# A change to a kernel

A Trainium2 kernel in raw Bass for eight cores. Each change is traced through the code before it is run; then its result is given, and at the end why.

## The inputs

The reference program's inputs, by name, type and shape, before any split over the cores:

~~~text
L0_attn_x: float32 [32, 512, 256]
L0_attn_ln_w: float32 [256]
L0_attn_ln_b: float32 [256]
L0_attn_w_xproj: float32 [256, 192]
L0_attn_w_dt: float32 [64, 256]
L0_attn_b_dt: float32 [256]
L0_attn_A_log: float32 [256, 64]
L0_attn_Dp: float32 [256]
L0_attn_w_out: float32 [256, 256]
L0_ffn_Win: float32 [256, 64]
L0_ffn_bin_: float32 [64]
L0_ffn_W1: float32 [64, 16]
L0_ffn_b1: float32 [64, 16]
L0_ffn_W2: float32 [64, 16]
L0_ffn_b2: float32 [64]
L0_ffn_Wout: float32 [64, 256]
L0_ffn_bout: float32 [256]
~~~

## The kernel

This version passes the check below. Parts that the changes do not touch are left out, as marked.

~~~python
import concourse.bass as bass
from concourse import mybir
from contextlib import ExitStack
F32 = mybir.dt.float32
BF16 = mybir.dt.bfloat16
ALU = mybir.AluOpType
ACT = mybir.ActivationFunctionType
AX = mybir.AxisListType
class Signal:
    def __init__(self, handle, per_tile, tiles):
        self.handle, self.per_tile, self.tiles = handle, per_tile, tiles
class Step:
    setup = None
    def __init__(self, r):
        self.r = r
    def of(self, signal, tile, count=None):
        per = signal.per_tile
        value = min(per * (self.r + tile) + (per if count is None else count), per * signal.tiles)
        return (signal.handle, value) if value > 0 else (self.setup.handle, 1)
def build(nc, x, per_row, x_proj, dt_proj, out_proj, bout, out, NS, M, INNER):
    TOKENS, D = x.shape
    P = 128
    H2 = D // P
    RANK = dt_proj.shape[0] - 1
    SEQ = 512
    TILES = TOKENS // P
    TC = 64
    CHUNKS = TOKENS // TC
    SEQ_TILES = SEQ // P
    G = 4
    QD = P // G
    QT = TC // G
    PARTS = 3 * H2
    TERMS = 3 * PARTS
    W = TC + 1
    UNITS = 8
# ... lines 37 to 43 stand in the diff
    STATS_X, NORM_X, TURN_X, SCALE_X = 0, 2, 7, 8
# ... lines 45 to 51 stand in the diff
    LAST_Y, LAST_MIX, LAST_TILE = 4, 6, {7: (0, 1), 8: (2, 3), 10: (4, 5)}
    TURN_X1, COPY_X1, SUM_S, HIDDEN = 4, 4, 5, (5, 6, 7, 8)
    SUM_G, BIAS_G, SUM_F, ADD_X1 = (9, 10), 10, 12, 11
    assert H2 * NS == P and RANK + NS == P and H2 * M == P and UC * TC == 1024
    ctx = ExitStack()
    with ctx:
        def sb(name, shape, dt=F32):
            return ctx.enter_context(nc.sbuf_tensor(name, shape, dt))
        def sig(name, per_tile=1):
            return Signal(ctx.enter_context(nc.semaphore(name)), per_tile, TILES)
        delta_dram = nc.dram_tensor("delta_parts", (TILES, PARTS, P * P), BF16, kind="Internal").ap()
        dx_dram = nc.dram_tensor("dx_parts", (TILES, PARTS, P * P), BF16, kind="Internal").ap()
        b_dram = nc.dram_tensor("b_parts", (TILES, PARTS, P * P), BF16, kind="Internal").ap()
        a_dram = nc.dram_tensor("a_parts", (1, PARTS, P * P), BF16, kind="Internal").ap()
        state = sb("state", [P, 2, P, W])
        decay = sb("decay", [P, 4, UC, W])
        a_rows = sb("a_rows", [P, QD, P], BF16)
        b_rows = sb("b_rows", [P, 2, QT, P], BF16)
        delta_rows = sb("delta_rows", [P, 2, G, QD // 2, TC], BF16)
        dx_rows = sb("dx_rows", [P, 2, G, QT, P], BF16)
        c_cols = sb("c_cols", [P, 2, TC, 32])
        x_in = sb("x_in", [P, D])
        x_ln = sb("x_ln", [P, D])
# ... lines 75 to 90 left out
        y_tok = sb("y_tok", [P, P])
        z_t = sb("z_t", [P, H2, P])
        x_res = sb("x_res", [P, D])
        x1 = sb("x1", [P, D])
        x1_ln = sb("x1_ln", [P, D])
# ... lines 96 to 101 left out
        y_out = sb("y_out", [P, D])
# ... lines 103 to 105 left out
        wdt_sb = sb("wdt_sb", [RANK + 1, D])
        bout_sb = sb("bout_sb", [P, D])
# ... lines 108 to 111 left out
        def parts_of(packed, shapes):
# ... lines 113 to 116 left out
            assert at == packed.shape[1]
            return views
        per_row_sb = sb("per_row_sb", list(per_row.shape))
        A_log_sb, by_half, by_pair, b1w2, b2_bin = parts_of(
            per_row_sb, ((H2, NS), (3, H2), (3, NK), (2, INNER), (1, 2)))
        x_proj_sb = sb("x_proj_sb", list(x_proj.shape))
        wx_sb, = parts_of(x_proj_sb, ((H2, RANK + 2 * NS),))
        out_proj_sb = sb("out_proj_sb", list(out_proj.shape))
        wout_sb, win_sb, fout_sb = parts_of(out_proj_sb, ((H2, D), (H2, P), (1, D)))
        x_rec = sb("x_rec", [P, 1])
        minus_half = sb("minus_half", [P, 2])
        def ps(name, shape):
            return ctx.enter_context(nc.psum_tensor(name, shape, F32))
        exponent_ps = ps("exponent_ps", [P, 1024])
        input_ps = ps("input_ps", [P, 1024])
        y_ps = ps("y_ps", [P, 512])
        tr_ps = ps("tr_ps", [P, 512])
        proj_ps = ps("proj_ps", [P, 512])
# ... lines 135 to 149 stand in the diff
        c_placed = sig("c_placed", 4)
        y_summed = sig("y_summed", 2)
        y_copied = sig("y_copied", 2)
        y_turned = sig("y_turned", 2)
        z_made = sig("z_made", 2)
        b_written = sig("b_written", 64)
        delta_written = sig("delta_written", 32)
        dx_written = sig("dx_written", 64)
        delta_loaded = [sig(f"delta_loaded{h}", 128) for h in range(2)]
        rows_loaded = [sig(f"rows_loaded{k}", 128) for k in range(2)]
        x_loaded = sig("x_loaded", 16)
        stats_made = sig("stats_made", 5)
        rstd_made = sig("rstd_made")
        normed = sig("normed")
        root_placed = sig("root_placed")
        x_turned = sig("x_turned")
        x_scaled = sig("x_scaled", 4)
# ... lines 167 to 185 left out
        mixed = sig("mixed")
# ... lines 187 to 200 left out
        def is_chunk(c):
            return 0 <= c < CHUNKS
        def slot_before(st, k, s):
            if s > 0:
                return st, k, s - 1
            return (st, 0, UNITS - 1) if k else (Step(st.r - 1), 1, UNITS - 1)
        def first_chunk(st, k):
            return 2 * st.r + k + 1 == 0
        def first_input_ps(s):
            return exponent_ps if s % 2 == 0 else input_ps
        def last_chunk(st, k):
            return 2 * st.r + k == CHUNKS - 1
        def exponent_of(st, k, s):
            return input_ps if last_chunk(st, k) and s % 2 else exponent_ps
        def first_units(st, slot):
            return [u for u in range(UNITS) if st.r == -1 and FIRST_INPUTS[u] == slot]
        def y_slot(st, k, after):
            return UNITS * k + after if st.r < TILES or k == 0 else LAST_Y + after // 2
# ... lines 219 to 222 left out
        def post_of(st, tile):
            return post_ps if st.r + tile < TILES - 1 else input_ps[:, 512:]
        def x1_of(st, tile):
            return x1 if st.r + tile < TILES - 1 else x_in
        def run_finish(finish, st, slot):
# ... lines 228 to 230 left out
            for s in LAST_TILE.get(slot, ()) if st.r == TILES else ():
                finish(Step(TILES + 1), s)
        def run_steps(step):
            for i in range(-LEAD, TILES + LAG):
                step(Step(i))
# ... lines 236 to 240 left out
            return dram[:, g * 2 * QT * P:(g + 1) * 2 * QT * P].rearrange("r (q c) -> q r c", c=P)
        def normalise(eng, st, n, src, dst, signal, tile):
            eng.wait_ge(*st.of(signal, tile, 1))
            eng.tensor_scalar(dst[:, :], src[:, :], moments[:, n, 0:1], rstd[:, n, 1:2],
                              ALU.subtract, ALU.mult).then_inc(signal.handle, 1)
        OLD = LEAD - 1
        def softplus_rest_of_u(eng, st):
            eng.wait_ge(*st.of(u_made, OLD))
            eng.tensor_scalar(sp_c[:, :, :], sp_u[:, :, :], -1.0, None, ALU.add).then_inc(softplus_steps.handle, 1)
            eng.wait_ge(*st.of(softplus_steps, OLD, 1))
            eng.tensor_tensor(sp_c[:, :, :], sp_c[:, :, :], sp_e[:, :, :], ALU.subtract)\
               .then_inc(softplus_steps.handle, 1)
        def softplus_sum(eng, st):
            eng.wait_ge(*st.of(r_made, OLD))
            eng.wait_ge(*st.of(softplus_steps, OLD, 2))
            eng.tensor_tensor(sp_c[:, :, :], sp_c[:, :, :], sp_r[:, :, :], ALU.mult).then_inc(softplus_steps.handle, 1)
# ... lines 257 to 262 stand in the diff
            eng.tensor_tensor(sp_e[:, :, :], sp_t[:, :, :], xn_t[:, (st.r + OLD) % 2, :, :], ALU.mult)\
               .then_inc(softplus_steps.handle, 1)
        def rest_of_delta(eng, st):
            eng.wait_ge(*st.of(delta_cast, OLD))
            eng.wait_ge(*st.of(softplus_steps, OLD))
            eng.tensor_tensor(sp_t[:, :, :], sp_t[:, :, :], delta_parts[:, 0, :, :], ALU.subtract)\
               .then_inc(delta_rest.handle, 1)
            eng.wait_ge(*st.of(delta_rest, OLD, 1))
            eng.tensor_copy(delta_parts[:, 1, :, :], sp_t[:, :, :]).then_inc(delta_rest.handle, 1)
            eng.wait_ge(*st.of(delta_rest, OLD, 2))
            eng.tensor_tensor(delta_parts[:, 2, :, :], sp_t[:, :, :], delta_parts[:, 1, :, :], ALU.subtract)\
               .then_inc(delta_rest.handle, 1)
        def rest_of_dx(eng, st):
            eng.wait_ge(*st.of(dx_rest, OLD))
            eng.tensor_copy(dx_parts[:, :, 1, :], dx_tok[:, :, :]).then_inc(dx_last.handle, 1)
            eng.wait_ge(*st.of(dx_last, OLD, 1))
            eng.tensor_tensor(dx_parts[:, :, 2, :], dx_tok[:, :, :], dx_parts[:, :, 1, :], ALU.subtract)\
               .then_inc(dx_last.handle, 1)
        def first_of_all(st):
            return st.r + OLD == 0
        def dx_slot(st):
            return TURN_DX_FIRST if first_of_all(st) else TURN_DX
        def dx_in_psum():
            return proj_ps[:, 0:D].rearrange("p (h g q) -> p h q g", h=H2, g=G)
        def by_row_groups(tokens):
            return tokens.rearrange("p h (q g) -> p h q g", g=G)
        def b_in_psum():
            return proj_ps[:, P:P + NS]
        def both_blocks(a):
            return b_parts[:, a, :, :].rearrange("p h (b c) -> p (h b) c", c=NS)[:, 0:2 * H2:3, :]
        Step.setup = setup_done
        block = ctx.enter_context(nc.Block())
        @block.sync
# ... lines 296 to 305 stand in the diff
                    sp.dma_start(a_dram[:, 3 * h:3 * h + 3, :].rearrange("o a (p c) -> p (o a) c", c=P),
                                 a_parts[:, :, h, :]).then_inc(a_written.handle, 16)
            def load_a():
                sp.wait_ge(a_written.handle, 16 * H2)
                sp.wait_ge(a_rows_zeroed.handle, 1)
                for g in range(G):
                    sp.dma_start(a_rows[32 * g:32 * g + TERMS, :, :].rearrange("p q c -> p (q c)"),
                                 all_parts_thrice(a_dram[0, :, g * QD * P:(g + 1) * QD * P])
                                 ).then_inc(a_loaded.handle, 16)
            def load_delta(st, k, half):
                if not is_chunk(2 * st.r + k):
                    return
                sp.wait_ge(*st.of(exponent_filled, 0, 8 * (k - 1) + 4 * (half + 1)))
                for g in range(G):
                    lo = k * P * TC + (g * QD + half * (QD // 2)) * TC
                    sp.dma_start(delta_rows[32 * g:32 * g + TERMS, half, g, :, :].rearrange("p q t -> p (q t)"),
                                 every_part_thrice(delta_dram[st.r, :, lo:lo + QD // 2 * TC])
                                 ).then_inc(delta_loaded[half].handle, 16)
            def load_b(st, k):
                if not is_chunk(2 * st.r + 2 + k):
                    return
                sp.wait_ge(*st.of(b_written, 1))
                sp.wait_ge(*st.of(input_filled, 0, 8 * k + 8))
                for g in range(G):
                    lo = (2 * g + k) * QT * P
                    sp.dma_start(b_rows[32 * g:32 * g + TERMS, k, :, :].rearrange("p q c -> p (q c)"),
                                 every_part_thrice(b_dram[st.r + 1, :, lo:lo + QT * P])
                                 ).then_inc(rows_loaded[k].handle, 16)
            def load_dx(st, k):
                if not is_chunk(2 * st.r + 2 + k):
                    return
                sp.wait_ge(*st.of(dx_written, 1))
                sp.wait_ge(*st.of(input_filled, 0, 8 * k + 8))
                for g in range(G):
                    lo = (2 * g + k) * QT * P
                    sp.dma_start(dx_rows[32 * g:32 * g + TERMS, k, g, :, :].rearrange("p q c -> p (q c)"),
                                 all_parts_thrice(dx_dram[st.r + 1, :, lo:lo + QT * P])
                                 ).then_inc(rows_loaded[k].handle, 16)
            def write_b(st):
                sp.wait_ge(*st.of(b_last, 2))
                for g in range(G):
                    sp.dma_start(token_group(b_dram[st.r + 2], g),
                                 b_parts[g:P:G, :, :, :].rearrange("p a h c -> p (a h) c")
                                 ).then_inc(b_written.handle, 16)
            def write_delta(st):
                sp.wait_ge(*st.of(delta_rest, 2))
                for k in range(2):
                    sp.dma_start(
                        delta_dram[st.r + 2, :, k * P * TC:(k + 1) * P * TC].rearrange("r (p t) -> p r t", t=TC),
                        delta_parts[:, :, :, k * TC:(k + 1) * TC].rearrange("p a h t -> p (a h) t")
                    ).then_inc(delta_written.handle, 16)
            def write_dx(st):
                sp.wait_ge(*st.of(dx_last, 2))
                for g in range(G):
                    sp.dma_start(token_group(dx_dram[st.r + 2], g),
                                 dx_parts[g:P:G, :, :, :].rearrange("p h a c -> p (h a) c")
                                 ).then_inc(dx_written.handle, 16)
            def load_x(tile):
                sp.dma_start(x_in[:, :], x[tile * P:(tile + 1) * P, :]).then_inc(x_loaded.handle, 16)
            def next_x(st):
                sp.wait_ge(*st.of(normed, LEAD))
                load_x(st.r + LEAD + 1)
            def first_steps():
# ... lines 369 to 382 stand in the diff
                load_dx(Step(-1), 1)
                load_delta(Step(0), 0, 1)
                next_x(Step(-1))
# ... lines 386 to 391 stand in the diff
                load_b(st, 0)
                load_dx(st, 0)
                load_delta(st, 1, 1)
                if is_tile(r + LEAD + 1):
                    next_x(st)
                if is_tile(r - 1):
                    sp.wait_ge(*st.of(x1_steps, -2, 1))
# ... lines 399 to 415 stand in the diff
            for written in (out_stored, b_written, delta_written, dx_written):
                sp.wait_ge(written.handle, written.per_tile * TILES)
        @block.tensor
        def _(pe):
            mm = pe.matmul
            pe.wait_ge(setup_done.handle, 1)
            pe.wait_ge(weights_loaded.handle, 16 * WEIGHT_LOADS)
# ... lines 423 to 429 stand in the diff
                    pe.wait_ge(*st.of(delta_loaded[s // 4], 0, 64 * (k + 1)))
                for q in range(4 * s, 4 * s + 4):
                    last = mm(exponent_of(st, k, s)[:, (q % 4) * G * TC:(q % 4 + 1) * G * TC], a_rows[:, q, :],
                              delta_rows[:, s // 4, :, q % (QD // 2), :], start=True, stop=True)
                last.then_inc(exponent_filled.handle, 1)
            def scan_input(st, k, s):
                kn = (k + 1) % 2
                filled = first_input_ps(s) if first_chunk(st, k) else input_ps
                if first_chunk(st, k):
                    if s >= 2:
                        pe.wait_ge(first_placed[s % 2].handle, s // 2)
                else:
# ... lines 442 to 447 stand in the diff
                    q = 2 * s + n
                    last = mm(filled[:, n * 512:(n + 1) * 512], b_rows[:, kn, q, :],
                              dx_rows[:, kn, :, q, :], start=True, stop=True)
                last.then_inc(input_filled.handle, 1)
            def last_y_sum(st, part):
                units, channels = UNITS // LAST_Y_PARTS, P // LAST_Y_PARTS
                ch = slice(part * channels, (part + 1) * channels)
                pe.wait_ge(*st.of(c_placed, 0))
                pe.wait_ge(*st.of(decay_made, 0))
                pe.wait_ge(*st.of(scanned, 0, UNITS + (part + 1) * units))
                for q in range(QT):
                    for g in range(G):
                        t = QT * g + q
                        last = mm(input_ps[32 * g:32 * g + 32, ch], c_cols[:, 1, t, :], state[:, 1, ch, 1 + G * q + g],
                                  start=(q == 0), stop=(q == QT - 1))
                if part == LAST_Y_PARTS - 1:
                    last.then_inc(y_summed.handle, 1)
            def turn_y(st, k):
                pe.wait_ge(*st.of(y_copied, 0, k - 1))
                if k == 0:
                    pe.wait_ge(*st.of(t_taken, LEAD - 1))
                else:
                    pe.wait_ge(*st.of(x_scaled, LEAD))
                pe.transpose(tr_ps[:, 0:P], y_tok[:, :], ident[:, :]).then_inc(y_turned.handle, 1)
            def y_sum(st, k, s):
                kp = (k + 1) % 2
                if s == 0:
                    pe.wait_ge(*st.of(c_placed, 0, 2 * k))
                    pe.wait_ge(*st.of(y_copied, 0, k - 1))
                    pe.wait_ge(*st.of(scanned, 0, 8 * k))
                for n in range(2):
                    for g in range(G):
                        t = QT * g + 2 * s + n
                        last = mm(y_ps[32 * g:32 * g + 32, 0:P], c_cols[:, kp, t, :], state[:, kp, :, 1 + G * (2 * s + n) + g],
                                  start=(s == 0 and n == 0), stop=(s == UNITS - 1 and n == 1))
                if s == UNITS - 1:
                    last.then_inc(y_summed.handle, 1)
            def step(st):
# ... lines 486 to 491 stand in the diff
                    for s in range(UNITS):
                        if is_chunk(2 * r + k):
                            exponent(st, k, s)
                        before, kb, sb = slot_before(st, k, s)
                        if is_chunk(2 * before.r + kb - 1) and before.r < TILES:
                            y_sum(before, kb, sb)
                        for part in range(LAST_Y_PARTS):
                            if UNITS * (2 * r + k) + s == LAST_Y_SUM[part] + UNITS * (CHUNKS - 1):
                                last_y_sum(Step(TILES - 1), part)
                        if is_chunk(2 * before.r + kb + 1) and not first_chunk(before, kb):
                            scan_input(before, kb, sb)
                        for c in range(2):
                            if UNITS * k + s == y_slot(st, c, Y_TURN) and is_chunk(2 * r + c - 2):
                                turn_y(st, c)
                        for unit in first_units(st, UNITS * k + s):
                            scan_input(st, 1, unit)
                        prepare(st, UNITS * k + s)
                        run_finish(finish, st, UNITS * k + s)
            def prepare(st, slot):
                r = st.r
                if slot == TURN_X and is_tile(r + LEAD):
                    pe.wait_ge(*st.of(normed, LEAD))
                    pe.wait_ge(*st.of(root_placed, LEAD))
                    pe.wait_ge(*st.of(z_made, 0, -1))
# ... lines 516 to 532 left out
                if slot == SUM_DT and is_tile(r + LEAD):
                    pe.wait_ge(*st.of(proj_copied, LEAD, 1))
                    pe.wait_ge(*st.of(z_made, 0, 0))
                    for h in range(H2):
                        last = mm(tr_ps[:, h * P:(h + 1) * P], wdt_sb[:, h * P:(h + 1) * P], dtr_t[:, :],
# ... lines 538 to 546 left out
            def finish(st, slot):
                r = st.r
                for h in range(H2):
                    if slot == mix_slot(st, h) and is_tile(r - 1):
                        pe.wait_ge(*st.of(z_made, -1))
# ... lines 552 to 555 left out
                        last = mm(post_of(st, -1)[:, 0:D], z_t[:, h, :], wout_sb[:, h, :],
# ... lines 557 to 572 left out
                if slot in SUM_G:
                    part = NK // len(SUM_G)
                    at = SUM_G.index(slot) * part
                    pe.wait_ge(*st.of(hidden_made, -2))
                    for n in range(at, at + part):
                        half = n % 2
                        last = mm(post[half * M:(half + 1) * M, 2 * P:3 * P], w2_diag[:, n, :], hidden[:, n, :],
                                  start=(n < 2), stop=(n >= NK - 2))
                    if slot == SUM_G[-1]:
                        last.then_inc(g_summed.handle, 1)
                if slot == SUM_F:
                    pe.wait_ge(*st.of(g_made, -2))
                    mm(post[:, 0:D], g_t[:, :], fout_sb[:, 0, :], start=True, stop=True).then_inc(f_summed.handle, 1)
            run_steps(step)
        @block.scalar
        def _(act):
            act.preload_act_table_set("natural_log_exp_and_others")
            act.wait_ge(per_row_loaded.handle, 16)
            act.activation(a_exp[:, :, :], A_log_sb, ACT.Exp).then_inc(setup_act.handle, 1)
            act.wait_ge(setup_done.handle, 1)
            def place_input(st, k, s, filled):
# ... lines 594 to 603 stand in the diff
                    for s in range(UNITS):
                        if is_chunk(2 * r + k):
                            act.wait_ge(*st.of(exponent_filled, 0, 8 * k + s + 1))
                            act.wait_ge(*st.of(scanned, 0, 8 * k + s + 1 - 4))
                            act.activation(decay[:, s % 4, :, 1:W],
                                           exponent_of(st, k, s)[:, :].rearrange("p (d t) -> p d t", t=TC),
                                           ACT.Exp).then_inc(decay_made.handle, 1)
                        before, kb, sb = slot_before(st, k, s)
                        if is_chunk(2 * before.r + kb + 1) and not first_chunk(before, kb):
                            place_input(before, kb, sb, input_ps)
                        slot = UNITS * k + s
                        for unit in first_units(st, slot):
                            if unit % 2 == 0:
                                place_input(st, 1, unit, first_input_ps(unit))
                        if slot == TAKE_T and is_tile(r + LEAD):
                            act.wait_ge(*st.of(dt_summed, LEAD))
                            act.wait_ge(*st.of(delta_rest, LEAD - 1))
                            for to, f in ((sp_ln, ACT.Abs), (sp_t, ACT.Relu)):
                                act.activation(to[:, :, :], tr_ps[:, 0:D].rearrange("p (h t) -> p h t", h=H2), f)\
                                   .then_inc(t_taken.handle, 1)
                        if slot == EXP_T and is_tile(r + LEAD - 1):
                            act.wait_ge(*st.of(t_taken, LEAD - 1))
                            act.wait_ge(*st.of(dx_turned, LEAD - 2))
                            act.activation(sp_e[:, :, :], sp_ln[:, :, :], ACT.Exp, scale=-1.0)\
                               .then_inc(e_made.handle, 1)
                        if slot == SUM_U and is_tile(r + LEAD - 1):
                            act.wait_ge(*st.of(e_made, LEAD - 1))
                            act.activation(sp_u[:, :, :], sp_e[:, :, :], ACT.Identity, bias=1.0)\
                               .then_inc(u_made.handle, 1)
                        if slot == LN_U and is_tile(r + LEAD - 1):
                            act.wait_ge(*st.of(u_made, LEAD - 1))
                            act.activation(sp_ln[:, :, :], sp_u[:, :, :], ACT.Ln).then_inc(ln_made.handle, 1)
                        if slot == RECIP_U and is_tile(r + LEAD - 1):
# ... lines 637 to 646 stand in the diff
                act.wait_ge(c_zeroed.handle, 1)
                act.wait_ge(*st.of(y_summed, 0, k - 1))
                act.wait_ge(*st.of(proj_copied, 0))
                for h in range(H2):
                    rows = slice(h * NS, (h + 1) * NS)
                    dst = c_cols[rows, k, :, :].rearrange("p (g q) c -> p g (q c)", g=G)
                    act.activation(dst[:, :, h:h + 34 * (QT - 1) + 1:34],
                                   c_t[RANK:P, st.r % C_RING, k * TC:(k + 1) * TC].rearrange("p (q g) -> p g q", g=G),
                                   ACT.Copy).then_inc(c_placed.handle, 1)
            def prepare(st, slot):
                if is_tile(st.r + OLD):
                    if slot == (dx_slot(st) + 1 if first_of_all(st) else DELTA_FIRST):
                        act.wait_ge(*st.of(softplus_steps, OLD, 5))
                        act.wait_ge(*st.of(delta_written, OLD - 1))
                        act.activation(delta_parts[:, 0, :, :], sp_t[:, :, :], ACT.Copy).then_inc(delta_cast.handle, 1)
                    if slot == dx_slot(st):
                        act.wait_ge(*st.of(dx_turned, OLD))
                        act.wait_ge(*st.of(dx_written, OLD - 1))
                        act.activation(by_row_groups(dx_parts[:, :, 0, :]), dx_in_psum(), ACT.Copy)\
# ... lines 666 to 668 left out
                if slot == SCALE_X:
                    act.wait_ge(*st.of(x_turned, LEAD))
                    act.wait_ge(*st.of(softplus_steps, LEAD - 2))
                    act.wait_ge(*st.of(z_made, -1, 0))
# ... lines 673 to 676 left out
                    for h in range(H2):
                        act.activation(xd_t[:, (st.r + LEAD) % RING, h, :], tr_ps[:, h * P:(h + 1) * P],
                                       ACT.Copy, scale=by_half[:, 2, h:h + 1]).then_inc(x_scaled.handle, 1)
                if slot == PROJECT:
                    act.wait_ge(*st.of(projected, LEAD))
                    act.activation(dtr_t[0:RANK, :], proj_ps[0:RANK, 0:P], ACT.Copy).then_inc(proj_copied.handle, 1)
                    act.wait_ge(*st.of(c_placed, LEAD - C_RING))
                    act.activation(c_t[RANK:P, (st.r + LEAD) % C_RING, :], proj_ps[RANK:P, 0:P], ACT.Copy)\
                       .then_inc(proj_copied.handle, 1)
                    act.wait_ge(*st.of(b_written, LEAD - 1))
                    act.activation(both_blocks(0), b_in_psum().unsqueeze(1).broadcast_to([P, H2, NS]), ACT.Copy)\
                       .then_inc(b_cast.handle, 1)
                if slot == (B_MIDDLE if st.r >= 0 else PROJECT + 1):
                    act.wait_ge(*st.of(b_rest, LEAD))
                    act.activation(both_blocks(1), b_tok[:, :].unsqueeze(1).broadcast_to([P, H2, NS]), ACT.Copy)\
                       .then_inc(b_cast.handle, 1)
            def feed_forward(st, slot):
# ... lines 694 to 696 left out
                if slot == COPY_X1:
                    act.wait_ge(*st.of(x1_turned, -2))
                    act.activation(x1_t[:, :, :], post[:, 0:D].rearrange("p (h t) -> p h t", h=H2), ACT.Copy)\
# ... lines 700 to 706 left out
                part = NK // len(HIDDEN)
                at = HIDDEN.index(slot) * part
                act.wait_ge(ffn_biased.handle, 1)
# ... lines 710 to 712 left out
                for n in range(at, at + part):
# ... lines 714 to 717 left out
        def _(dve):
# ... lines 719 to 735 left out
            def split_a():
                dve.wait_ge(setup_act.handle, 1)
                rest = a_exp[:, :, :]
                then(dve.tensor_scalar(rest, rest, -1.0, None, ALU.mult))
                for a in range(3):
                    for h in range(H2):
                        part = a_parts[:, a, h, h * NS:(h + 1) * NS]
                        then(dve.tensor_copy(part, a_exp[:, h, :]))
                        if a < 2:
                            then(dve.tensor_tensor(a_exp[:, h, :], a_exp[:, h, :], part, ALU.subtract))
                dve.engine_nop().then_inc(a_split.handle, 1)
            def ffn_constants():
                then = made(ffn_setup)
                then(dve.tensor_scalar(hidden_bias[:, :], by_pair[:, 0, :], b2_bin[:, 0, 1:2], None, ALU.mult))
                then(dve.tensor_tensor(hidden_bias[:, :], hidden_bias[:, :], by_pair[:, 1, :], ALU.add))
                then(dve.tensor_copy(g_bias[0:M, :], b2_bin[0:M, 0, 0:1]))
                dve.engine_nop().then_inc(ffn_biased.handle, 1)
            def step(st):
# ... lines 754 to 768 stand in the diff
                            dve.tensor_tensor_scan(stretch, decay[:, s % 4, :, :].rearrange("p d t -> p (d t)"),
                                                   stretch, 0.0, ALU.mult, ALU.add).then_inc(scanned.handle, 1)
                        for c in range(2):
                            if UNITS * k + s == y_slot(st, c, Y_TURN + 1) and is_chunk(2 * r + c - 2):
# ... lines 773 to 786 stand in the diff
                                first_input_ps(s)[:, :].rearrange("p (t d) -> p d t", t=2 * G)
                                ).then_inc(first_placed[1].handle, 1)
            def make_z(st, k):
                dve.wait_ge(*st.of(y_turned, 0, k - 1))
                dve.wait_ge(*st.of(mixed, -2))
                tokens = slice(k * TC, (k + 1) * TC)
                dve.tensor_tensor(z_t[:, :, tokens].rearrange("p h (q g) -> p h q g", g=G),
                                  tr_ps[:, 0:P].rearrange("p (g q h) -> p h q g", g=G, h=H2),
                                  xd_t[:, (st.r - 1) % RING, :, tokens].rearrange("p h (q g) -> p h q g", g=G),
                                  ALU.add).then_inc(z_made.handle, 1)
            def prepare(st, slot):
                r = st.r
                if r == -LEAD and slot == NORM_X + 1:
                    split_a()
                for unit in first_units(st, slot):
                    if unit % 2:
                        place_first(unit)
                if r < 0 and is_tile(r + OLD):
                    if slot == LN_U:
# ... lines 806 to 811 stand in the diff
                    dve.tensor_tensor(by_row_groups(dx_tok[:, :, :]), dx_in_psum(), by_row_groups(dx_parts[:, :, 0, :]),
                                      ALU.subtract).then_inc(dx_rest.handle, 1)
                    if first_of_all(st):
                        rest_of_dx(dve, st)
                        rest_of_delta(dve, st)
                if not is_tile(r + LEAD):
                    return
                if slot == STATS_X:
                    dve.wait_ge(*st.of(x_loaded, LEAD))
                    dve.bn_stats(stats[:, 0, :], x_in[:, :]).then_inc(stats_made.handle, 1)
                    dve.wait_ge(*st.of(stats_made, LEAD, 1))
                    dve.bn_aggr(moments[:, 0, :], stats[:, 0, :]).then_inc(stats_made.handle, 1)
                    dve.wait_ge(*st.of(stats_made, LEAD, 2))
                    dve.tensor_scalar(rstd[:, 0, 0:1], moments[:, 0, 1:2], EPS, None, ALU.add)\
                       .then_inc(stats_made.handle, 1)
# ... lines 827 to 831 left out
                if slot == NORM_X:
                    dve.wait_ge(*st.of(rstd_made, LEAD))
                    dve.wait_ge(*st.of(x_turned, LEAD - 1))
                    dve.scalar_tensor_tensor(x_ln[:, :], x_in[:, :], moments[:, 0, 0:1],
                                             rstd[:, 1, 0:1].broadcast_to([P, D]), ALU.subtract, ALU.mult)\
# ... lines 837 to 847 left out
            def finish(st, slot):
                r = st.r
                if slot == add_x_slot(st) and is_tile(r - 1):
                    dve.wait_ge(*st.of(mixed, -1))
                    dve.wait_ge(*st.of(res_loaded, -1))
                    dve.tensor_tensor(x1_of(st, -1)[:, :], post_of(st, -1)[:, 0:D], x_res[:, :], ALU.add)\
# ... lines 854 to 866 left out
                if slot == ADD_X1:
# ... lines 868 to 870 left out
                    dve.tensor_tensor(y_out[:, :], post[:, 0:D], x1_tile[:, :], ALU.add).then_inc(out_made.handle, 1)
            run_steps(step)
        @block.gpsimd
        def _(pool):
# ... lines 875 to 878 left out
            for half in range(2):
                pool.memset(state[:, 0, 64 * half:64 * (half + 1), 0], 0.0).then_inc(carried.handle, 1)
# ... lines 881 to 883 left out
            def carry(st, k, half):
                c = 2 * st.r + k
                if not (is_chunk(c) and is_chunk(c + 1)):
                    return
                ch = slice(64 * half, 64 * (half + 1))
                pool.wait_ge(*st.of(scanned, 0, 8 * k + 4 * (half + 1)))
                dst = state[:, (k + 1) % 2, ch, 0]
                if k == 1 and st.r % SEQ_TILES == SEQ_TILES - 1:
                    pool.memset(dst, 0.0).then_inc(carried.handle, 1)
                else:
                    pool.tensor_copy(dst, state[:, k, ch, W - 1]).then_inc(carried.handle, 1)
            def w2_diagonals():
                last = w2_diag[:, NK - 1, :]
                pool.tensor_tensor(last, ident[:, 0:M], ident[:, M:2 * M], ALU.add).then_inc(diag_made.handle, 1)
                pool.wait_ge(diag_made.handle, 1)
                for n in range(NK):
                    op = pool.tensor_scalar(w2_diag[:, n, :], last, by_pair[:, 2, n:n + 1], None, ALU.mult)
                op.then_inc(ffn_ready.handle, 1)
# ... lines 902 to 906 left out
            def step(st):
                r = st.r
                new = is_tile(r + LEAD)
                old = is_tile(r + LEAD - 1) and r + LEAD - 1 > 0
# ... lines 911 to 920 left out
                        .then_inc(rstd_made.handle, 1)
                    pool.wait_ge(*st.of(rstd_made, LEAD))
                    pool.wait_ge(*st.of(x_turned, LEAD - 1))
                    pool.tensor_scalar(root_diag[:, :], ident[:, :], rstd[:, 1, 1:2], None, ALU.mult)\
                        .then_inc(root_placed.handle, 1)
                if r == -LEAD:
                    zero(dx_rows[:, :, :, :, :].rearrange("p k g q c -> p (k g q c)"), rows_zeroed)
                if r == -LEAD + 1:
                    zero(delta_rows[:, :, :, :, :].rearrange("p k g q t -> p (k g q t)"), rows_zeroed)
                    for k in range(2):
                        for at in range(0, TC, TC // 2):
                            last = pool.memset(c_cols[:, k, at:at + TC // 2, :], 0.0)
                    last.then_inc(c_zeroed.handle, 1)
                    w2_diagonals()
                if old and r >= 0:
# ... lines 936 to 944 stand in the diff
                    pool.tensor_tensor(x1_tile[:, :], x1_tile[:, :], bout_sb[:, :], ALU.add)\
                        .then_inc(x1_biased.handle, 1)
                carry(st, 1, 0)
                if old:
                    rest_of_dx(pool, st)
                carry(st, 1, 1)
            run_steps(step)
def kernel(L0_attn_x, L0_attn_ln_w, L0_attn_ln_b, L0_attn_w_xproj, L0_attn_w_dt, L0_attn_b_dt, L0_attn_A_log,
           L0_attn_Dp, L0_attn_w_out, L0_ffn_Win, L0_ffn_bin_, L0_ffn_W1, L0_ffn_b1, L0_ffn_W2, L0_ffn_b2,
           L0_ffn_Wout, L0_ffn_bout):
    import numpy as np
    import concourse.bacc as bacc
    from concourse.bass_utils import run_bass_kernel_spmd
    def halves(v):
        return np.asarray(v).reshape(2, 128).T
# ... lines 960 to 965 left out
    (D, NS), (M, INNER), RANK = A_log.shape, W2.shape, np.asarray(L0_attn_w_dt).shape[0]
# ... lines 967 to 981 left out
    weights = {
        "per_row": per_row,
        "x_proj": by_rows(np.concatenate([w_xproj[:, :RANK], w_xproj[:, RANK + NS:], w_xproj[:, RANK:RANK + NS]],
                                         axis=1)),
        "dt_proj": np.concatenate([np.asarray(L0_attn_w_dt), np.asarray(L0_attn_b_dt).reshape(1, -1)]),
        "out_proj": np.concatenate([by_rows(L0_attn_w_out), doubled(L0_ffn_Win),
                                    twice(np.asarray(L0_ffn_Wout))], axis=1),
        "bout": np.asarray(L0_ffn_bout).reshape(1, -1),
# ... lines 990 to 1000 left out
~~~

## The check

Each version is built for the chip and then run in the instruction-level simulator with its race detector on. The run must end, and the outputs must be finite and agree with the reference within bounds. A version can fail by a data race, a semaphore race, a deadlock, NaN or inf, wrong values, a read of memory that it has not written, or a refusal by the build. The simulator fills memory that was never written with NaN and refuses most reads of bytes that still belong to an earlier tile.

## Change 1, to the kernel above

~~~diff
--- before.py
+++ after.py
@@ -37,7 +37,7 @@
     UC = P // UNITS
     NK = INNER // 2
     EPS = 1e-5
-    WEIGHT_LOADS = 4
+    WEIGHT_LOADS = 2
     LEAD, LAG = 3, 2
     RING = 5
     C_RING = 4
@@ -45,7 +45,7 @@
     PROJECT, B_REST, B_MIDDLE, B_LAST, SUM_DT, TAKE_T = 13, 12, 15, 15, 15, 15
     EXP_T, SUM_U, LN_U, RECIP_U, TURN_DX_FIRST, TURN_DX = 0, 1, 2, 3, 4, 9
     DX_REST, DELTA_FIRST = 9, 8
-    FIRST_INPUTS = (4, 4, 5, 6, 8, 9, 11, 12)
+    FIRST_INPUTS = (15,) * 8
     Y_TURN, PLACE_C = 2, 4
     MIX, ADD_X = (14, 15), 14
     LAST_Y_PARTS, LAST_Y_SUM = 2, (8, 11)
@@ -135,15 +135,16 @@
         post_ps = ps("post_ps", [P, 512])
         (per_row_loaded, weights_loaded, ident_zeroed, ident_made, rows_zeroed, a_rows_zeroed, c_zeroed,
          setup_dve, setup_act, setup_done, a_split, a_written, a_loaded, ffn_setup, ffn_biased, diag_made,
-         ffn_ready) = (
+         ffn_ready, late_weights) = (
             sig(name, 0) for name in (
                 "per_row_loaded", "weights_loaded", "ident_zeroed", "ident_made", "rows_zeroed", "a_rows_zeroed",
                 "c_zeroed", "setup_dve", "setup_act", "setup_done", "a_split", "a_written", "a_loaded", "ffn_setup",
-                "ffn_biased", "diag_made", "ffn_ready"))
+                "ffn_biased", "diag_made", "ffn_ready", "late_weights"))
         exponent_filled = sig("exponent_filled", 16)
         decay_made = sig("decay_made", 16)
         input_filled = sig("input_filled", 16)
         input_placed = sig("input_placed", 16)
+        rest_placed = sig("rest_placed", 2)
         first_placed = [sig(f"first_placed{p}", 0) for p in range(2)]
         scanned = sig("scanned", 16)
         carried = sig("carried", 4)
@@ -257,6 +258,7 @@
             eng.wait_ge(*st.of(softplus_steps, OLD, 3))
             eng.tensor_tensor(sp_c[:, :, :], sp_ln[:, :, :], sp_c[:, :, :], ALU.subtract)\
                .then_inc(softplus_steps.handle, 1)
+        def softplus_end(eng, st):
             eng.wait_ge(*st.of(softplus_steps, OLD, 4))
             eng.tensor_tensor(sp_t[:, :, :], sp_t[:, :, :], sp_c[:, :, :], ALU.add).then_inc(softplus_steps.handle, 1)
             eng.wait_ge(*st.of(softplus_steps, OLD, 5))
@@ -296,10 +298,8 @@
         def _(sp):
             sp.dma_start(x_in[:, :], x[0:P, :]).then_inc(x_loaded.handle, 16)
             sp.dma_start(per_row_sb[:, :], per_row).then_inc(per_row_loaded.handle, 16)
-            loads = [sp.dma_start(dst, src).then_inc(weights_loaded.handle, 16) for dst, src in (
-                (x_proj_sb[:, :], x_proj), (wdt_sb[:, :], dt_proj), (out_proj_sb[:, :], out_proj),
-                (bout_sb[:, :], bout.to_broadcast([P, D])))]
-            assert len(loads) == WEIGHT_LOADS
+            sp.dma_start(x_proj_sb[:, :], x_proj).then_inc(weights_loaded.handle, 16)
+            sp.dma_start(wdt_sb[:, :], dt_proj).then_inc(weights_loaded.handle, 16)
             def write_a():
                 sp.wait_ge(a_split.handle, 1)
                 for h in range(H2):
@@ -369,14 +369,15 @@
                 next_x(Step(-3))
                 write_a()
                 write_b(Step(-2))
+                next_x(Step(-2))
                 load_a()
-                next_x(Step(-2))
                 load_b(Step(-1), 0)
                 write_dx(Step(-2))
                 write_delta(Step(-2))
-                sp.wait_ge(rows_zeroed.handle, 2)
+                sp.wait_ge(rows_zeroed.handle, 1)
                 load_dx(Step(-1), 0)
                 sp.wait_ge(*Step(-1).of(delta_written, 1))
+                sp.wait_ge(rows_zeroed.handle, 2)
                 load_delta(Step(0), 0, 0)
                 write_b(Step(-1))
                 load_b(Step(-1), 1)
@@ -386,6 +387,8 @@
                 write_dx(Step(-1))
                 write_delta(Step(-1))
                 write_b(Step(0))
+                sp.dma_start(out_proj_sb[:, :], out_proj).then_inc(late_weights.handle, 16)
+                sp.dma_start(bout_sb[:, :], bout.to_broadcast([P, D])).then_inc(late_weights.handle, 16)
             def step(st):
                 r = st.r
                 load_delta(st, 1, 0)
@@ -399,17 +402,17 @@
                     sp.dma_start(x_res[:, :], x[(r - 1) * P:r * P, :]).then_inc(res_loaded.handle, 16)
                 load_b(st, 1)
                 load_dx(st, 1)
+                sp.wait_ge(*st.of(delta_written, 1))
+                load_delta(Step(r + 1), 0, 0)
                 if is_tile(r - 2):
                     sp.wait_ge(*st.of(out_made, -2))
                     sp.dma_start(out[(r - 2) * P:(r - 1) * P, :], y_out[:, :]).then_inc(out_stored.handle, 16)
-                sp.wait_ge(*st.of(delta_written, 1))
-                load_delta(Step(r + 1), 0, 0)
                 if is_tile(r + 2):
                     write_dx(st)
                     write_delta(st)
+                load_delta(Step(r + 1), 0, 1)
                 if is_tile(r + LEAD):
                     write_b(Step(r + 1))
-                load_delta(Step(r + 1), 0, 1)
             first_steps()
             for i in range(TILES + LAG):
                 step(Step(i))
@@ -423,7 +426,7 @@
             def exponent(st, k, s):
                 pe.wait_ge(*st.of(decay_made, 0, 8 * k + s - (1 if last_chunk(st, k) and s > 0 else 0)))
                 if last_chunk(st, k) and s == 1:
-                    pe.wait_ge(*st.of(input_placed, 0, UNITS))
+                    pe.wait_ge(*st.of(rest_placed, 0, 1))
                 if st.r == 0 and k == 0 and s == 0:
                     pe.wait_ge(first_placed[0].handle, UNITS // 2)
                 if s % 4 == 0:
@@ -442,6 +445,8 @@
                     if 2 * st.r + k == 0 and s == 0:
                         pe.wait_ge(first_placed[1].handle, UNITS // 2)
                     pe.wait_ge(*st.of(input_placed, 0, 8 * k + s))
+                    if s == 0:
+                        pe.wait_ge(*st.of(rest_placed, 0, k))
                 if s == 0:
                     pe.wait_ge(*st.of(rows_loaded[kn], k))
                 for n in range(2):
@@ -486,6 +491,8 @@
                 r = st.r
                 if r == 0:
                     pe.wait_ge(a_loaded.handle, 16 * G)
+                if r == 1:
+                    pe.wait_ge(late_weights.handle, 16 * WEIGHT_LOADS)
                 if r == LAG:
                     pe.wait_ge(ffn_ready.handle, 1)
                 for k in range(2):
@@ -594,10 +601,13 @@
                 act.wait_ge(*st.of(input_filled, 0, 8 * (k + 1) + s + 1))
                 if s == UNITS - 1 and not first_chunk(st, k):
                     act.wait_ge(*st.of(carried, 0, 2 * k + 2))
-                act.activation(state[:, (k + 1) % 2, :, 1 + 2 * G * s:1 + 2 * G * (s + 1)],
-                               filled[:, :].rearrange("p (t d) -> p d t", t=2 * G),
-                               ACT.Copy)\
-                   .then_inc(first_placed[0].handle if first_chunk(st, k) else input_placed.handle, 1)
+                placed = first_placed[0] if first_chunk(st, k) else input_placed
+                parts = 2 if s == UNITS - 1 else 1
+                for part in range(parts):
+                    ch = slice(part * (P // parts), (part + 1) * (P // parts))
+                    act.activation(state[:, (k + 1) % 2, ch, 1 + 2 * G * s:1 + 2 * G * (s + 1)],
+                                   filled[:, :].rearrange("p (t d) -> p d t", t=2 * G)[:, ch, :],
+                                   ACT.Copy).then_inc((rest_placed if part else placed).handle, 1)
             def step(st):
                 r = st.r
                 for k in range(2):
@@ -637,10 +647,19 @@
                             act.wait_ge(*st.of(ln_made, LEAD - 1))
                             act.activation(sp_r[:, :, :], sp_ln[:, :, :], ACT.Exp, scale=-1.0)\
                                .then_inc(r_made.handle, 1)
+                        for c in range(2):
+                            if slot == y_slot(st, c, 0) and is_chunk(2 * r + c - 2):
+                                copy_y(st, c)
                         if s == PLACE_C:
                             place_c(st, k)
                         prepare(st, slot)
                         run_finish(feed_forward, st, slot)
+            def copy_y(st, k):
+                act.wait_ge(*st.of(y_summed, 0, k - 1))
+                act.wait_ge(*st.of(y_turned, 0, k - 2))
+                sums = y_ps if 2 * st.r + k - 2 < CHUNKS - 1 else input_ps
+                act.activation(y_tok[:, :].rearrange("p (g q) -> p g q", g=G),
+                               sums[:, 0:P].rearrange("p (q g) -> p g q", g=G), ACT.Copy).then_inc(y_copied.handle, 1)
             def place_c(st, k):
                 if not is_chunk(2 * st.r + k):
                     return
@@ -754,15 +773,14 @@
                 r = st.r
                 for k in range(2):
                     for s in range(UNITS):
-                        for c in range(2):
-                            if UNITS * k + s == y_slot(st, c, 0) and is_chunk(2 * r + c - 2):
-                                copy_y(st, c)
                         if is_chunk(2 * r + k):
                             dve.wait_ge(*st.of(decay_made, 0, 8 * k + s + 1))
                             if s == 0:
                                 for placed in first_placed if 2 * r + k == 0 else ():
                                     dve.wait_ge(placed.handle, UNITS // 2)
                                 dve.wait_ge(*st.of(input_placed, 0, 8 * k))
+                            if s == UNITS // 2:
+                                dve.wait_ge(*st.of(rest_placed, 0, k))
                             if s % 4 == 0:
                                 dve.wait_ge(*st.of(carried, 0, 2 * k + 1 + s // 4))
                             stretch = state[:, k, UC * s:UC * (s + 1), :].rearrange("p d t -> p (d t)")
@@ -773,14 +791,8 @@
                                 make_z(st, c)
                         prepare(st, UNITS * k + s)
                         run_finish(finish, st, UNITS * k + s)
-                if r == -1:
+                if r == -2:
                     ffn_constants()
-            def copy_y(st, k):
-                dve.wait_ge(*st.of(y_summed, 0, k - 1))
-                dve.wait_ge(*st.of(y_turned, 0, k - 2))
-                sums = y_ps if 2 * st.r + k - 2 < CHUNKS - 1 else input_ps
-                dve.tensor_copy(y_tok[:, :].rearrange("p (g q) -> p g q", g=G),
-                                sums[:, 0:P].rearrange("p (q g) -> p g q", g=G)).then_inc(y_copied.handle, 1)
             def place_first(s):
                 dve.wait_ge(input_filled.handle, s + 1)
                 dve.tensor_copy(state[:, 0, :, 1 + 2 * G * s:1 + 2 * G * (s + 1)],
@@ -806,6 +818,7 @@
                         softplus_rest_of_u(dve, st)
                     if slot == RECIP_U:
                         softplus_sum(dve, st)
+                        softplus_end(dve, st)
                 if is_tile(r + OLD) and slot == (dx_slot(st) + 1 if first_of_all(st) else DX_REST):
                     dve.wait_ge(*st.of(dx_cast, OLD))
                     dve.wait_ge(*st.of(dx_last, OLD - 1))
@@ -936,9 +949,13 @@
                     softplus_rest_of_u(pool, st)
                     softplus_sum(pool, st)
                 carry(st, 0, 0)
+                if old and r >= 0:
+                    softplus_end(pool, st)
                 carry(st, 0, 1)
                 if old:
                     rest_of_delta(pool, st)
+                if r == LAG:
+                    pool.wait_ge(late_weights.handle, 16 * WEIGHT_LOADS)
                 if is_tile(r - 2):
                     pool.wait_ge(*st.of(x1_normed, -2))
                     x1_tile = x1_of(st, -2)
~~~

### Trace

1. The diff, in order.
 - `WEIGHT_LOADS` 4→2; `FIRST_INPUTS` all 15 (input_ps, exponent_ps, state half 0).
 - New semaphores `late_weights` (plain) and `rest_placed` (2 per tile).
 - `softplus_end` split off `softplus_sum` (sp_t, sp_c, sp_e).
 - SP: only x_proj and wdt load first; `next_x(Step(-2))` before `load_a`; `rows_zeroed` waits 1, then 2; out_proj and bout load after `write_b(Step(0))`; step order of delta loads, store and `write_b`.
 - PE: `rest_placed` waits in `exponent` and `scan_input`; `late_weights` at r == 1.
 - ACT: unit 7 placed in two channel halves; `copy_y` arrives (y_ps, input_ps, y_tok).
 - DVE: `copy_y` leaves; `rest_placed` wait at s == 4; `ffn_constants` at r == -2; `softplus_end` after `softplus_sum`.
 - Pool: `softplus_end` after `carry(st, 0, 0)`; `late_weights` wait at r == LAG.

2. First inputs. In slot 15 of r = -1, PE runs units 0..7 in a row, even in exponent_ps and odd in input_ps. Can unit 2 overwrite unit 0 unread? `pe.wait_ge(first_placed[s % 2].handle, s // 2)` asks for first_placed[0] ≥ 1, which is unit 0's placement. ACT runs 0, 2, 4, 6 with input_filled 16·(-1)+16+s+1 = s+1. DVE runs 1, 3, 5, 7 on the same number. Each placement waits only for its own fill, and each fill for a placement two units back, so the chain advances.
 The input rows come from `rows_loaded[0]` ≥ 128, from `load_b(Step(-1), 0)` and `load_dx(Step(-1), 0)`. They need tile 0's b, dx and delta, made in steps -3 and -2. No SP wait before them needs slot 15 of step -1. TAKE_T on ACT follows the placements and SUM_DT on PE follows the fills, so no crossing arises. In step 0, `exponent` waits first_placed[0] ≥ 4, and the first `scan_input` into input_ps waits first_placed[1] ≥ 4. Both reuses are covered.

3. Counts of the split placement. Only s == 7 has two parts, and the first chunk's unit 7 is odd and goes through DVE, so ACT never splits a first-chunk unit. Placement (r, k, 7) makes input_placed 16r+8k+8 on channels 0–63 and rest_placed 2r+k+1 on 64–127.
 DVE at (r, k), s = 0 waits input_placed 16r+8k, the first half of (r, k-1, 7). Scans s = 0..3 touch channels 0..63. At s = 4 it waits rest_placed 2r+k, exactly the second half of that placement. For r = 0, k = 0 the value is 0 and `of` yields setup_done; the first_placed waits cover that chunk. For r = 3, k = 1 the numbers are 56 and 7. Nothing in channels 64..127 is scanned early.

4. Could PE refill input_ps while ACT still reads the second half? Both halves read both banks. `scan_input` at s = 0 waits rest_placed 2r+k, the previous chunk's second half. ScalarE is strict FIFO in the Trainium skill's PSUM page, and the increment sits on the reading activation itself, so the first half has ended too. In the last chunk odd exponents go to input_ps; s == 1 waits rest_placed 2r+1, from placement (r, 0, 7), with r = TILES-1. Its maximum is 2·TILES-1, which is reached. ACT performs that placement in slot 8, after decay unit 0, which PE has already filled. Closed.

5. The write side of state. Placement overwrites the chunk before last. PE issues `y_sum(before, kb, sb)` ahead of `scan_input(before, kb, sb)`, and the placement waits input_filled. Matmuls complete in order. The carry wait, `carried 2 * k + 2`, stands before both halves. Carry writes column 0, placement columns 1 up. Disjoint.

6. `copy_y` on ACT. At (r, k, 0) ACT does decay 0, the previous unit 7, then the copy, which waits y_summed 2r+k-1. PE's slot (r, k, 0) is exponent, `y_sum` unit 7, `scan_input` unit 7, so y_summed comes before the input that ACT needs first. PE's next `y_sum` s = 0, at slot (r, k, 1), waits y_copied 2r+k-1, incremented in ACT's slot 0. Earlier work there (EXP_T: t_taken of tile r+2, dx_turned of tile r+1) is from the step before. No cycle.
 The last chunk copies at slot 4 of r = TILES from input_ps columns 0–127, after `last_y_sum` at slots 0 and 3. `post_of` uses `input_ps[:, 512:]`, another bank. y_tok reuse keeps its y_turned wait. ACT reads PSUM and writes fp32 SBUF, which is legal.

7. Waits that left DVE. `copy_y` took y_summed and y_turned with it. `make_z` still waits y_turned for tr_ps. Scans are ordered through input_placed, rest_placed, decay_made and carried, so none leaned on the removed waits.

8. Softplus. The steps are 1–2 in the rest, 3–4 in the sum, 5–6 in the end: six as before. Could moving the end behind `carry(st, 0, 0)` lock up? That carry waits scanned 16r+4, DVE slots 0–3. ACT first needs step 5 at DELTA_FIRST, slot 8; PE needs the end at TURN_DX, slot 9. Scans 0–3 depend on neither. xn_t has two slots, and SCALE_X in the next step waits all steps of that tile. DVE's r < 0 branch calls sum then end, so tiles 0 and 1 are also complete.

9. Late weights. wout first serves the mix at `is_tile(r - 1)`, r = 1; win and fout serve at r = 2. PE waits late_weights ≥ 32 at r == 1. bout_sb is read by Pool at r = 2 after its own wait of 32, both loads' full total. Does SP reach those loads? `write_b(Step(0))` needs b_last of tile 2, made at r = -1, independent of them. Early PE work needs x_proj and wdt, covered by weights_loaded 32. Left-out lines might read these tensors on another engine; the printed ones do not.

10. SP order. `load_dx(Step(-1), 0)` needs dx_rows zeroed: Pool's first printed zero with rows_zeroed is dx_rows, at -LEAD, and delta_rows follows one step later. `load_delta(Step(0), 0, 0)` comes after the wait for 2. The body of `zero` is left out; the old wait of 2 for two calls agrees with one increment each. `load_a` still precedes `load_b`. `next_x(Step(-2))` waits normed of tile 1, which needs no a_rows, since PE waits a_loaded only at r = 0.
 In a step, `load_delta(r+1, 0, 0)` waits exponent_filled 16r+12 (PE slot 11) and delta_written of tile r+1, written in step r-1. `load_delta(r+1, 0, 1)` waits 16r+16. Delaying `write_b(r+1)` behind it holds b_written of tile r+3, wanted by ACT at PROJECT of step r+1. PE slot 15 of step r does not need that. No ring.

11. `ffn_constants` at r == -2 reads per_row data and chains on its own ffn_setup. DVE waits `setup_act` in `split_a` at r = -3, and ACT's Exp that increments it waits per_row_loaded, so per_row has landed before step -2's end. Nothing else writes hidden_bias in printed lines.

12. Weighing. No step left a fault open. The riskiest new access is the scan of channels 0–63 while ACT still writes 64–127, closed by `dve.wait_ge(*st.of(rest_placed, 0, k))` and PE's matching wait. The zero helper and unseen weight readers leave a small doubt. The forecast is a pass.

Verdict before the run: it passes the check (chance of passing: 88 in 100).

### Result

The version failed with a data race.

~~~text
PsumBankConflict: PSUM bank conflict (core 0): PE WRITE(tr_ps) and the earlier DVE READ(tr_ps) both use PSUM bank 5, partitions 0-31, and nothing orders them: the earlier instruction is DVE instruction #550 and engine PE is only synchronized with DVE instructions through #549.
Prior Instruction I-10294 : DVE TensorTensor wait:S[mixed]>=15 out=[dt.float32@z_t_set:[[256, 128], [128, 2], [1, 64]]] in=[dt.float32@tr_ps_set:[[512, 128], [1, 2], [2, 16], [32, 4]], dt.float32@xd_t_set:[[1280, 128], [128, 2], [1, 64]]] op=AluOpType.add  update:S[z_made]++1
Current Instruction I-6300 :  PE Matmult wait:S[x_scaled]>=64 out=[dt.float32@tr_ps_set:[[512, 128], [1, 128]]] in=[dt.float32@ident_set:[[128, 128], [1, 128]], dt.float32@y_tok_set:[[128, 128], [1, 128]]] start_tensor_calc=True stop_tensor_calc=True is_transpose=True tile_size=(128, 128) tile_position=(0, 0)  update:S[y_turned]++1
~~~

## Trying a fix

The DVE instruction of the message is `make_z`: `mixed` ≥ 15 is `st.of(mixed, -2)`, so r = 16. The PE instruction is `turn_y` with k = 1; its `x_scaled` ≥ 64 is capped and old. Thus `make_z(st, 0)` may still read `tr_ps` when the next transpose overwrites it. At r = 16 that transpose stands at slot 5, the read at slot 3. While `copy_y` ran on DVE at slot 4, `y_copied` proved the read over; moving it to ACT set the fault off. Earlier steps have `scanned` at slot 9, but r = 16 has no `y_sum` or `TURN_X`. PE must wait for the preceding `z_made`: 2r + k - 2, here 31. Putting this wait in `turn_y` also guards k = 0, whose earlier read is otherwise ordered only indirectly, and leaves the copy on ACT.

~~~diff
--- before.py
+++ after.py
@@ -469,4 +469,5 @@
                     last.then_inc(y_summed.handle, 1)
             def turn_y(st, k):
+                pe.wait_ge(*st.of(z_made, 0, k - 2))
                 pe.wait_ge(*st.of(y_copied, 0, k - 1))
                 if k == 0:
~~~

The count 2r + k - 2 is the `make_z` just before each `turn_y`: 30 and 31 at r = 16, and 0 at r = 1, k = 0, where `of` falls back to `setup_done`. The old DVE order of `make_z` then `copy_y` implied the same dependence, so no new ring is expected. PE issues the transpose and mix that the awaited read needs earlier. A second order once lent by DVE's copy, in left-out lines, is the remaining risk. Chance of passing: 86 in 100.

The patched version passed the check.

The pass confirms that `z_made` 31 closes the race without a ring; it was not run on a chip. The patch cures the fault and leaves `copy_y` on ACT; PE can no longer transpose ahead of the `make_z` before. "r = 16 has no `y_sum`" is false: slot 0 still runs unit 7. "Ordered only indirectly" is false for k = 0: PE's `finish` already waits `z_made` 2r - 2 one step earlier, so that wait is redundant.

## Why change 1 failed

A completed increment on a compute instruction of an in-order engine such as DVE also vouches for that engine's earlier compute work, and that cover goes when the instruction moves. A DMA's increment does not always give such cover for earlier DMAs of its queue. The Trainium skill's PSUM page gives the chip's rule: an overlapping PE write and VectorE read on one bank and quadrant raise PSUM_COLLISION and spoil the data; whether they overlap in time there is not run.

The trace in hindsight. The gap is in step 7, whose printed sentences hold but do not go far enough: "`make_z` still waits y_turned for tr_ps. Scans are ordered through input_placed, rest_placed, decay_made and carried, so none leaned on the removed waits." It listed the waits that left DVE, and checked only the write-before-read side of tr_ps. It never asked what the moved increment had been telling PE about DVE's queue.

Step 6 examined the last chunk's copy but only for y_tok, input_ps and cycles; it did not follow `y_copied` on to `turn_y`. Evaluating `y_slot` at r = TILES would have shown the order to ask about. Step 12's "No step left a fault open" therefore fell too. The placement counts of steps 3 and 4 (56 and 7; 2·TILES-1) hold on recount.

To carry over. When an instruction moves to another engine, list for each semaphore it increments what a waiter learned from the old engine's earlier work, especially reads that guard a PSUM buffer's reuse. Check those edges again in the tail steps, where the other instructions that supplied the order no longer run.
